# Row maxima turned on the Vector engine instead of through the PSUM ring, with the start-up order of loads, statistics and first products rearranged

A Trainium2 kernel in raw Bass, reviewed for correctness before it was run.

## The reference

~~~python
import numpy as np
import jax
import jax.numpy as jnp
def _softmax(x, axis=-1):
    return jax.nn.softmax(x, axis=axis)
def _gelu(x):
    return jax.nn.gelu(x, approximate=True)
def _silu(x):
    return jax.nn.silu(x)
def _sigmoid(x):
    return jax.nn.sigmoid(x)
def _layernorm(x, axis=-1, eps=1e-05):
    m = jnp.mean(x, axis=axis, keepdims=True)
    v = jnp.var(x, axis=axis, keepdims=True)
    return (x - m) / jnp.sqrt(v + eps)
def _scatter_add(tgt, idx, src, axis=0):
    return tgt.at[idx].add(src)
def _segment_sum(src, seg, n):
    return jax.ops.segment_sum(src, seg, n)
kernel_name = 'mk_prb_d1_jaxref_r4_d9dd17'
def setup_inputs(seed: int=0):
    np.random.seed(seed)
    _w = jnp.asarray
    def _L0_attn_setup():
        import jax, jax.numpy as jnp
        import numpy as np
        EMBED = 256
        HEADS = 16
        GQA_GROUPS = 2
        KV_HEADS = HEADS // GQA_GROUPS
        HEAD_DIM = EMBED // HEADS
        ALIBI_ALPHA = 1.0
        START_I = 0
        N, S = (2, 512)
        def _alibi_bias(q_len, k_len):
            i = jnp.arange(1, HEADS + 1, dtype=jnp.float32)
            slopes = jnp.exp2(-ALIBI_ALPHA * (i + START_I)).reshape(1, HEADS, 1, 1)
            t_q = jnp.arange(q_len, dtype=jnp.float32)
            t_k = jnp.arange(k_len, dtype=jnp.float32)
            dist = jnp.abs(t_q[:, None] - t_k[None, :])
            return -dist[None, None] * slopes
        key = jax.random.key(seed)
        ks = jax.random.split(key, 6)
        x = jax.random.normal(ks[0], (N, S, EMBED), dtype=jnp.float32)
        sc = 1.0 / np.sqrt(EMBED)
        Wq = jax.random.normal(ks[1], (HEADS * HEAD_DIM, EMBED), dtype=jnp.float32) * sc
        Wk = jax.random.normal(ks[2], (KV_HEADS * HEAD_DIM, EMBED), dtype=jnp.float32) * sc
        Wv = jax.random.normal(ks[3], (KV_HEADS * HEAD_DIM, EMBED), dtype=jnp.float32) * sc
        Wo = jax.random.normal(ks[4], (EMBED, HEADS * HEAD_DIM), dtype=jnp.float32) * sc
        bo = jax.random.normal(ks[5], (EMBED,), dtype=jnp.float32) * 0.01
        return {'x': x, 'Wq': Wq, 'Wk': Wk, 'Wv': Wv, 'Wo': Wo, 'bo': bo}
    _L0_attn_in = _L0_attn_setup()
    def _L0_ffn_setup():
        import jax, jax.numpy as jnp
        import numpy as np
        B, S, IN, OUT = (4, 2048, 256, 256)
        EPS = 1e-06
        def _xla_quantized_matmul(x2d, weight_q, weight_scale):
            amax = jnp.max(jnp.abs(x2d), axis=-1, keepdims=True)
            x_scale = jnp.maximum(amax, EPS) / 127.0
            x_q = jnp.clip(jnp.round(x2d / x_scale), -128, 127).astype(jnp.int8)
            acc = jax.lax.dot_general(x_q, weight_q, (((1,), (1,)), ((), ())), preferred_element_type=jnp.int32)
            return acc.astype(jnp.float32) * x_scale * weight_scale[None, :]
        key = jax.random.key(seed)
        k1, k2, k3, k4 = jax.random.split(key, 4)
        x = jax.random.normal(k1, (B, S, IN), dtype=jnp.float32)
        weight_q = jax.random.randint(k2, (OUT, IN), -128, 128, dtype=jnp.int32).astype(jnp.int8)
        weight_scale = jax.random.uniform(k3, (OUT,), dtype=jnp.float32, minval=0.001, maxval=0.01)
        bias = jax.random.normal(k4, (OUT,), dtype=jnp.float32) * 0.01
        return {'x': x, 'weight_q': weight_q, 'weight_scale': weight_scale, 'bias': bias}
    _L0_ffn_in = _L0_ffn_setup()
    _d = {'L0_attn_x': _L0_attn_in['x'], 'L0_attn_Wq': _L0_attn_in['Wq'], 'L0_attn_Wk': _L0_attn_in['Wk'], 'L0_attn_Wv': _L0_attn_in['Wv'], 'L0_attn_Wo': _L0_attn_in['Wo'], 'L0_attn_bo': _L0_attn_in['bo'], 'L0_ffn_weight_q': _L0_ffn_in['weight_q'], 'L0_ffn_weight_scale': _L0_ffn_in['weight_scale'], 'L0_ffn_bias': _L0_ffn_in['bias']}
    _x0 = _d['L0_attn_x']
    _d['L0_attn_x'] = jax.random.normal(jax.random.fold_in(jax.random.key(seed), 1), (8, 1024, 256), dtype=_x0.dtype)
    del _x0
    return _d
def reference(L0_attn_x, L0_attn_Wq, L0_attn_Wk, L0_attn_Wv, L0_attn_Wo, L0_attn_bo, L0_ffn_weight_q, L0_ffn_weight_scale, L0_ffn_bias):
    def _L0_attn_ref(x, Wq, Wk, Wv, Wo, bo):
        import jax, jax.numpy as jnp
        import numpy as np
        EMBED = 256
        HEADS = 16
        GQA_GROUPS = 2
        KV_HEADS = HEADS // GQA_GROUPS
        HEAD_DIM = EMBED // HEADS
        ALIBI_ALPHA = 1.0
        START_I = 0
        N, S = (2, 512)
        def _alibi_bias(q_len, k_len):
            i = jnp.arange(1, HEADS + 1, dtype=jnp.float32)
            slopes = jnp.exp2(-ALIBI_ALPHA * (i + START_I)).reshape(1, HEADS, 1, 1)
            t_q = jnp.arange(q_len, dtype=jnp.float32)
            t_k = jnp.arange(k_len, dtype=jnp.float32)
            dist = jnp.abs(t_q[:, None] - t_k[None, :])
            return -dist[None, None] * slopes
        n, s, _ = x.shape
        q = (x @ Wq.T).reshape(n, s, HEADS, HEAD_DIM)
        k = (x @ Wk.T).reshape(n, s, KV_HEADS, HEAD_DIM)
        v = (x @ Wv.T).reshape(n, s, KV_HEADS, HEAD_DIM)
        k = jnp.repeat(k, GQA_GROUPS, axis=2)
        v = jnp.repeat(v, GQA_GROUPS, axis=2)
        energy = jnp.einsum('nqhd,nkhd->nhqk', q, k)
        energy = energy + _alibi_bias(s, s)
        attn = jax.nn.softmax(energy / jnp.sqrt(jnp.float32(HEAD_DIM)), axis=-1)
        out = jnp.einsum('nhqk,nkhd->nqhd', attn, v).reshape(n, s, HEADS * HEAD_DIM)
        return out @ Wo.T + bo
    def _L0_ffn_ref(x, weight_q, weight_scale, bias):
        import jax, jax.numpy as jnp
        import numpy as np
        B, S, IN, OUT = (4, 2048, 256, 256)
        EPS = 1e-06
        def _xla_quantized_matmul(x2d, weight_q, weight_scale):
            amax = jnp.max(jnp.abs(x2d), axis=-1, keepdims=True)
            x_scale = jnp.maximum(amax, EPS) / 127.0
            x_q = jnp.clip(jnp.round(x2d / x_scale), -128, 127).astype(jnp.int8)
            acc = jax.lax.dot_general(x_q, weight_q, (((1,), (1,)), ((), ())), preferred_element_type=jnp.int32)
            return acc.astype(jnp.float32) * x_scale * weight_scale[None, :]
        orig_shape = x.shape
        x2d = x.reshape(-1, orig_shape[-1])
        out = _xla_quantized_matmul(x2d, weight_q, weight_scale)
        out = out.reshape(*orig_shape[:-1], out.shape[-1])
        out = out + bias
        return out
    x = L0_attn_x
    xn = _layernorm(x, axis=-1)
    x = x + _L0_attn_ref(xn, L0_attn_Wq, L0_attn_Wk, L0_attn_Wv, L0_attn_Wo, L0_attn_bo) + _L0_ffn_ref(xn, L0_ffn_weight_q, L0_ffn_weight_scale, L0_ffn_bias)
    return x
_drawn_inputs = setup_inputs
def setup_inputs(seed=0):
    import zlib
    import numpy as np
    out = dict(_drawn_inputs(seed))
    spreads = {}
    factors = {'L0_attn_Wq': 3.98,
     'L0_attn_Wk': 3.882,
     'L0_attn_Wv': 3.261,
     'L0_attn_Wo': 3.259,
     'L0_attn_bo': 64.0,
     'L0_ffn_bias': 64.0}
    for name, (base, spread) in spreads.items():
        noise = np.random.default_rng([zlib.crc32(name.encode()), seed]).standard_normal(out[name].shape)
        drawn = base * np.exp(spread * noise) if base else spread * noise
        out[name] = jnp.asarray(drawn.astype(out[name].dtype))
    for name, factor in factors.items():
        out[name] = (out[name] * factor).astype(out[name].dtype)
    return out
~~~

## The kernel before

This version passed the check below.

Parts that the change does not touch are left out, as marked.

~~~python
from contextlib import ExitStack
import numpy as np
import concourse.bass as bass
import concourse.mybir as mybir
from concourse.alu_op_type import AluOpType as ALU
F32 = mybir.dt.float32
BF16 = mybir.dt.bfloat16
I8 = mybir.dt.int8
I32 = mybir.dt.int32
ACT = mybir.ActivationFunctionType
AX_X = mybir.AxisListType.X
P = 128
BATCH, SEQ, EMBED = 8, 1024, 256
HEADS, KV_HEADS, HEAD_DIM = 16, 8, 16
GROUP = HEADS // KV_HEADS
TOKENS = BATCH * SEQ
TILES = TOKENS // P
UNITS = BATCH * KV_HEADS
BLOCKS = SEQ // P
HALF = SEQ // 2
EC = EMBED // P
PARTS = 3
QK_CHUNKS = 3
STRIP = 32
STRIPS = P // STRIP
PAIRS = ((3, 0, 0, 0, 1), (2, 1, 0, 0, 1), (1, 2, 0, 0, 0))
SPLIT_ROWS = sum(p[0] for p in PAIRS) * HEAD_DIM
ALIBI_ROWS = 3 * BLOCKS
ROW_K = SPLIT_ROWS + ALIBI_ROWS
MAX_ROWS = 2
COL_K = ROW_K + MAX_ROWS
V_COLS = 32
MAXIMA = MAX_ROWS * GROUP * BLOCKS
LN_EPS = 1e-5
Q_EPS = 1e-6
Q_MAX = 127.0
ROUND = 12582912.0
SCALE = HEAD_DIM ** -0.5
PREP_AHEAD = 11
X_AHEAD = PREP_AHEAD + 5
PAIR = 2
TURNED = 4
NORMED = 3
TOKEN = 4
MEAN, VAR, RSTD, XINV = range(TOKEN)
SCALES = 8
OUT_BEHIND = 9
BANKS = 3
RING = 32
TURN = 32
QUARTER = SEQ // 4
LAST_PARTS = SEQ // QUARTER
PBUFS = 4
SETS = 4
SLOTS = 2 * BLOCKS
FIRST_PARTS = 4
FIRST_X = (0, 1, 4, 8, X_AHEAD)
FIRST_ROWS = 2 * len(PAIRS) + 1
def made_unit(t):
    return t - PREP_AHEAD + 1 + (t + 1) % PAIR
def projected_unit(t):
    return t + OUT_BEHIND - t % PAIR
def flags_of(u):
    pairs = u % PAIR == 1
# ... lines 65 to 83 left out
def ring_places():
    places = {}
    for u in range(UNITS):
        f = flags_of(u)
        for c in range(BLOCKS):
            items = [(u, c, e, h) for e in range(GROUP) for h in range(2)]
            if c == 1:
                items += [(u, "outputs", t % PAIR) for t in f["proj"] or f["made"]]
                items += [(u, "qkv", t % PAIR) for t in f["made"]]
            if c == 5 and not f["last"]:
                items.insert(3, (u, "maxima"))
            for item in items:
                places[item] = len(places)
    return places
PLACE = ring_places()
SET_LOADS = (1 + GROUP) * len(PAIRS) + 1
WHOLE_SET = SET_LOADS + 1
def alibi_rows():
    tok = np.arange(SEQ)
    block, inside = tok // P, tok % P
    onehot = (block[None, :] == np.arange(BLOCKS)[:, None]).astype(np.float64)
    far = np.arange(BLOCKS)[:, None] - block[None, :]
    q = np.stack([2.0 ** -(1 + e) * np.concatenate([onehot, onehot, onehot * inside])
# ... lines 107 to 113 left out
    return [a.astype(np.dtype("bfloat16")) for a in (q, k, d)]
def last_weights(wo):
    rows = np.zeros((GROUP, LAST_PARTS, HEAD_DIM, LAST_PARTS, EMBED), dtype=wo.dtype)
    for j in range(LAST_PARTS):
        rows[:, j, :, j, :] = wo.T[EMBED - GROUP * HEAD_DIM:].reshape(GROUP, HEAD_DIM, EMBED)
    return rows.reshape(P, LAST_PARTS, EMBED)
def build(nc, x, x_t, wqk_t, wv_t, wo_t, wo_last_t, w8_t, w_scale, bias_attn, bias_lin, q_alibi, k_alibi, diag,
          eye, parts_dram, token_dram, att_dram, out):
    ctx = ExitStack()
    with ctx:
        def sb(name, shape, dt=F32):
            return ctx.enter_context(nc.sbuf_tensor(name, shape, dt))
        def sem(name):
            return ctx.enter_context(nc.semaphore(name))
# ... lines 128 to 164 left out
        q_set = sb("q_set", [P, SETS, GROUP, SEQ], BF16)
        near_bias = sb("near_bias", [P, KV_HEADS, GROUP * P], BF16)
        near = sb("near", [P, KV_HEADS, GROUP * P])
        v_unit = sb("v_unit", [P, 2, BLOCKS, V_COLS])
        row_max = sb("row_max", [P, 2, GROUP, BLOCKS])
        neg_max = sb("neg_max", [P, MAX_ROWS, GROUP * BLOCKS], BF16)
        neg_max_t = sb("neg_max_t", [MAXIMA, P], BF16)
        probs = sb("probs", [P, PBUFS, GROUP, SEQ])
        pv_turned = sb("pv_turned", [P, HALF])
        rsum = sb("rsum", [P, HALF // TURN])
        att_normed = sb("att_normed", [P, HALF // 2])
        att_unit = sb("att_unit", [P, HALF // 2])
        att_t = sb("att_t", [P, 2, EC, P])
        att_last = sb("att_last", [P, EC, SEQ])
        out_tile = sb("out_tile", [P, 2, EMBED])
        ps_row = [ctx.enter_context(nc.psum_tensor(f"ps_row{i}", [P, SEQ], F32)) for i in range(2)]
        ps_ring = [ctx.enter_context(nc.psum_tensor(f"ps_ring{i}", [P, HALF], F32))
                   for i in range(BANKS)]
        ps_pv = ctx.enter_context(nc.psum_tensor("ps_pv", [P, HALF], F32))
# ... lines 184 to 194 left out
            if t < PREP_AHEAD and t % FIRST_PARTS >= 2:
                return parts_more[:, t % 2, :, :]
            return parts[:, t % 2, :, :]
        early = [(ps_row[i][:, 0:HALF], ps_row[i][:, HALF:SEQ]) for i in range(2)]
        def ring_bank(*item):
            return ps_ring[PLACE[item] % BANKS][:, :]
        def max_turn(bank):
            return bank.bitcast(BF16)[0:MAXIMA, 0:P]
        first_v = ps_ring[0][:, 0:P]
        first_turned = ps_ring[1][:, :].bitcast(BF16)[:, 0:EMBED]
        first_lin = ps_pv[:, 0:EMBED]
        def turned_blocks():
            return pv_turned[:, :].rearrange("p (i k c) -> p i k c", i=2, c=TURN)
        def last_bank(t):
# ... lines 209 to 255 left out
        set_loaded = [sem(f"set_loaded{i}") for i in range(SETS)]
        v_unit_ready = sem("v_unit_ready")
        row_scores = sem("row_scores")
        row_max_found = sem("row_max_found")
        max_split = sem("max_split")
        max_turned = sem("max_turned")
        max_t_ready = sem("max_t_ready")
        ring_filled = sem("ring_filled")
        ring_freed = sem("ring_freed")
        near_loaded = sem("near_loaded")
        near_ready = sem("near_ready")
        weighted = sem("weighted")
        pv_done = sem("pv_done")
# ... lines 269 to 281 left out
        CONSTS = 16 * 4
        FIRST_BOTH = min(t for t in range(PREP_AHEAD, TILES) if flags_of(made_unit(t))["proj"])
        ALIBI = 16
# ... lines 285 to 287 left out
        def wait_filled(eng, *item):
            eng.wait_ge(ring_filled, PLACE[item] + 1)
        def wait_freed(eng, *item):
            eng.wait_ge(ring_freed, PLACE[item] + 1)
        def wait_lin_kept(eng, t):
            u = made_unit(t)
# ... lines 294 to 317 left out
        def _(sp):
# ... lines 319 to 328 left out
            def wait_parts(tiles, par):
# ... lines 330 to 332 left out
                for t in (PREP_AHEAD, PREP_AHEAD + 1):
                    wait(sp, parts_stored[t % 2], 16 * len(range(t, tiles, 2)))
            def load_set(u, slot):
                g, tok = u % KV_HEADS, (u // KV_HEADS) * SEQ
                def rows(dst, chunk, row, pick, loaded=set_loaded[slot]):
                    at = 0
                    for n, q_part, q_step, k_part, k_step in PAIRS:
# ... lines 340 to 342 left out
                        if not step:
                            src = src.broadcast_to([HEAD_DIM, n, SEQ])
                        sp.dma_start(dst[at:at + n * HEAD_DIM, :], src).then_inc(loaded, 16)
                        at += n * HEAD_DIM
                pairs = KV_HEADS // (QK_CHUNKS - 1)
# ... lines 348 to 352 left out
                if u >= SETS - 1:
                    load_alibi(u, slot)
            def load_alibi(u, slot):
                g = u % KV_HEADS
                sp.dma_start(k_set[SPLIT_ROWS:COL_K, slot, :],
                             k_alibi[bass.ds(g, 1), :, :].rearrange("a r s -> (a r) s")).then_inc(
                                 first_rows_loaded if u == 0 else set_loaded[slot], 16)
            def place_max(u, slot):
                if u == 0:
                    sp.wait_ge(max_t_ready, 1)
                else:
                    wait_freed(sp, u - 1, "maxima")
                sp.dma_start(q_set[ROW_K:COL_K, slot, :, :].rearrange(
                    "m e (a r) -> m (e a) r", r=P),
                    neg_max_t[:, :]).then_inc(set_loaded[slot], 16)
            def store_att(u):
                wait(sp, att_unit_ready, u + 1)
                for e in range(GROUP):
                    dst = att_dram[bass.ds((u % KV_HEADS * GROUP + e) * HEAD_DIM, HEAD_DIM),
                                   bass.ds(u // KV_HEADS * SEQ, SEQ)]
                    sp.dma_start(dst.rearrange("d (j n) -> j d n", n=QUARTER),
# ... lines 374 to 395 left out
            sp.dma_start(wv[:, :, :], wv_t.rearrange("(c p) n -> p c n", p=P)).then_inc(wv_loaded, 16)
            for u in range(SETS - 1):
                load_alibi(u, u)
            sp.dma_start(q_set[SPLIT_ROWS:ROW_K, :, :, :].rearrange("r s e n -> r s (e n)"),
                         q_alibi.rearrange("r e n -> r (e n)").unsqueeze(1).broadcast_to(
                             [ALIBI_ROWS, SETS, GROUP * SEQ])).then_inc(alibi_loaded, 16)
            sp.dma_start(near_bias[:, :, :], diag.rearrange("g p n -> p g n")).then_inc(
                near_loaded, 16)
            def load_xt(t):
                if t >= PREP_AHEAD + TURNED:
                    sp.wait_ge(xt_shifted, t - TURNED - PREP_AHEAD + 1)
                sp.dma_start(xt[:, t % TURNED, :, :], x_t[:, t * P:(t + 1) * P].rearrange(
                    "(c p) n -> p c n", p=P)).then_inc(xt_loaded[t % 2], 16)
            def store_token(t):
# ... lines 410 to 416 left out
                sp.dma_start(token_b[:, t % 2, :, :].rearrange("p n j -> p (n j)"),
                             token_dram[t:t + 1, :, :].rearrange("a n j -> a (n j)").broadcast_to(
                                 [P, TOKEN * P])).then_inc(token_loaded[t % 2], 16)
            def next_x(t):
                wait(sp, x_loaded, 16 * (t - X_AHEAD))
                load_x(t)
            for t in range(3):
                store_parts(t, t % 2)
            for dst, src in ((wscale, w_scale), (bias, bias_attn), (bias2, bias_lin)):
                sp.dma_start(dst[:, :], src.unsqueeze(0).broadcast_to([P, EMBED])).then_inc(
                    consts_loaded, 16)
            store_parts(3, 1)
            sp.dma_start(wo[:, :, :], wo_t.rearrange("(c p) n -> p c n", p=P)).then_inc(
                consts_loaded, 16)
            sp.dma_start(wo_last[:, :, :], wo_last_t).then_inc(wo_last_loaded, 16)
            for t in range(4, BLOCKS):
                store_parts(t, t % 2)
            wait_parts(BLOCKS, 0)
            load_set(0, 0)
            for t in range(BLOCKS, PREP_AHEAD):
                store_parts(t, t % 2)
            for u in range(1, SETS - 1):
                load_set(u, u)
            for t in (PREP_AHEAD, PREP_AHEAD + 1):
                load_xt(t)
            store_token(PREP_AHEAD)
            load_token(PREP_AHEAD)
            place_max(0, 0)
            def unit(u, f):
# ... lines 446 to 493 left out
        def _(pool):
            pool.memset(half_pow[:, :], -0.5).then_inc(consts_made, 1)
            pool.memset(v_unit[:, :, :, HEAD_DIM + 1:V_COLS], 0.0).then_inc(consts_made, 1)
            pool.memset(v_unit[:, :, :, HEAD_DIM:HEAD_DIM + 1], 1.0).then_inc(consts_made, 1)
            pool.wait_ge(consts_made, 3)
            def find_rstd(t, par):
                wait(pool, stats_ready, 2 * (t + 1))
                wait(pool, xn_ready, t - 1)
                pool.tensor_scalar(var[:, par:par + 1], token_of(t)[:, VAR:VAR + 1], LN_EPS,
                                   1.0, ALU.add, ALU.mult).then_inc(rstd_ready, 1)
                wait(pool, rstd_ready, 2 * t + 1)
                pool.tensor_tensor(token_of(t)[:, RSTD:RSTD + 1], var[:, par:par + 1],
                                   half_pow[:, :], ALU.pow).then_inc(rstd_ready, 1)
            def find_low(t, par):
                wait(pool, middle_ready, t + 1)
                pool.tensor_tensor(parts_of(t)[:, 2, :], rest[:, par, :], parts_of(t)[:, 1, :],
                                   ALU.subtract).then_inc(low_ready, 1)
            def add_linear(t, linear, ready, count):
                here = base[:, t % RING, :]
                pool.tensor_tensor(here, here, bias[:, :], ALU.add).then_inc(ready, 1)
                wait(pool, ready, 2 * count + 1)
                pool.tensor_tensor(here, here, linear, ALU.add).then_inc(ready, 1)
            def weigh_first_linear(t):
                here = lin_first[:, t, :]
                pool.wait_ge(first_lin_ready, t + 1)
                pool.tensor_tensor(here, here, wscale[:, :], ALU.mult).then_inc(
                    first_lin_weighted, 1)
            def add_first_linear(t):
                pool.wait_ge(first_lin_weighted, t + 1)
                add_linear(t, lin_first[:, t, :], first_base_ready, t)
            def quantise(t):
                pool.wait_ge(first_scale_ready, 2 if t < BLOCKS else 4)
                wait(pool, xq_ready, 2 * t)
                pool.tensor_scalar(xround[:, :], xn_of(t), token_of(t)[:, XINV:XINV + 1], ROUND,
# ... lines 528 to 531 left out
                                   ALU.min).then_inc(xq_ready, 1)
            def gather_v(u, par):
                wait(pool, pv_done, BLOCKS * (u - 1))
                src = v_all[:, bass.ds((u // KV_HEADS) % (RING // BLOCKS) * BLOCKS, BLOCKS),
                            bass.ds(u % KV_HEADS * HEAD_DIM, HEAD_DIM)]
                pool.tensor_copy(v_unit[:, par, :, 0:HEAD_DIM], src).then_inc(v_unit_ready, 1)
            for t in range(3):
                find_rstd(t, t % 2)
            for t in range(PREP_AHEAD):
                if t + 3 < PREP_AHEAD:
                    find_rstd(t + 3, (t + 3) % 2)
                find_low(t, t % 2)
            for t in (PREP_AHEAD, PREP_AHEAD + 1):
                find_rstd(t, t % 2)
            for t in range(PREP_AHEAD):
                quantise(t)
            pool.wait_ge(consts_loaded, CONSTS)
            pool.tensor_tensor(bias[:, :], bias[:, :], bias2[:, :], ALU.add).then_inc(
                consts_made, 1)
            pool.wait_ge(consts_made, 4)
            pool.wait_ge(v_kept, BLOCKS)
            gather_v(0, 0)
            pool.wait_ge(near_ready, 1)
            pool.wait_ge(qkv_made, PREP_AHEAD)
            pool.wait_ge(lin_made, PREP_AHEAD)
            def weigh_near(u, c):
                wait_freed(pool, u, c, GROUP - 1, 1)
                here = probs[:, c % PBUFS, :, c * P:(c + 1) * P]
                pool.tensor_tensor(here, here, near[:, u % KV_HEADS, :].rearrange(
                    "p (e n) -> p e n", e=GROUP), ALU.mult).then_inc(weighted, 1)
            def split_max(u):
                pool.wait_ge(row_max_found, BLOCKS * GROUP * (u + 1))
                if u >= 2:
                    wait_filled(pool, u - 2, "maxima")
                maxima = row_max[:, u % 2, :, :].rearrange("p e a -> p (e a)")
                pool.tensor_copy(neg_max[:, 0, :], maxima).then_inc(max_split, 1)
                pool.wait_ge(max_split, 2 * u + 1)
                pool.tensor_tensor(neg_max[:, 1, :], maxima, neg_max[:, 0, :],
                                   ALU.subtract).then_inc(max_split, 1)
            def over_chunks(t, what):
                return token_b[:, t % 2, :, what].unsqueeze(1).broadcast_to([P, EC, P])
# ... lines 573 to 589 left out
            def round_turned(t):
                pool.wait_ge(xt_scaled, t - PREP_AHEAD + 1)
                wait(pool, xq_t_ready, t)
                pool.tensor_scalar(xround[:, :], xt_step[:, 1, :, :].rearrange("p c n -> p (c n)"),
                                   Q_MAX, ROUND, ALU.min, ALU.add).then_inc(xt_rounded, 1)
# ... lines 595 to 683 left out
        def _(dve):
# ... lines 685 to 710 left out
            def find_largest(t, par):
                dve.wait_ge(xn_ready, t + 1)
                dve.tensor_reduce(amax[:, par, :], xn[:, t % NORMED, :], AX_X, ALU.max,
                                  apply_absolute_value=True).then_inc(xscale_ready, 1)
            def find_scale(t, par):
# ... lines 716 to 722 left out
                dve.reciprocal(token[:, t % SCALES, XINV:XINV + 1], xscale[:, t % SCALES, :]).then_inc(xscale_ready, 1)
            def find_rest(t, par, bank):
                dve.wait_ge(high_ready, t + 1)
                wait(dve, low_ready, t - 1)
                dve.tensor_tensor(rest[:, par, :], bank[:, 0:QK_CHUNKS * P], parts_of(t)[:, 0, :],
                                  ALU.subtract).then_inc(rest_ready, 1)
            def first_stats(t):
                if t in FIRST_X:
                    dve.wait_ge(first_x_loaded[FIRST_X.index(t)], 16)
# ... lines 732 to 734 left out
            dve.wait_ge(eye_loaded, 16)
            dve.tensor_copy(eye_b[:, :], eye_f[:, :]).then_inc(w8_ready, 1)
            first_stats(1)
            normalise(1, 1)
            first_stats(2)
            find_first_largest(0)
            find_first_largest(1)
            for t in range(PREP_AHEAD):
                if t + 2 < PREP_AHEAD:
                    normalise(t + 2, t % 2)
                if t + 3 < PREP_AHEAD:
                    first_stats(t + 3)
                if t + 2 < PREP_AHEAD:
                    find_first_largest(t + 2)
                find_rest(t, t % 2, early[t % 2][1])
                if t == BLOCKS - 2:
                    find_first_scales(0, BLOCKS, 0)
            find_first_scales(BLOCKS, PREP_AHEAD, 2)
            dve.wait_ge(w8_loaded, 16)
            dve.tensor_copy(w8[:, :, :], w8_words[:, :, :].bitcast(I8)).then_inc(w8_ready, 1)
            def reduce_block(u, par, e, qb):
                dve.wait_ge(row_scores, BLOCKS * (GROUP * u + e) + qb + 1)
                if e == 0 and qb == 0:
                    wait(dve, max_split, 2 * (u - 1))
                dve.tensor_reduce(row_max[:, par, e, qb:qb + 1], ps_row[qb % 2][:, :], AX_X,
                                  ALU.max, negate=True).then_inc(row_max_found, 1)
            def split_first_max():
                dve.wait_ge(row_max_found, BLOCKS * GROUP)
                maxima = row_max[:, 0, :, :].rearrange("p e a -> p (e a)")
                dve.tensor_copy(neg_max[:, 0, :], maxima).then_inc(max_split, 1)
                dve.wait_ge(max_split, 1)
                dve.tensor_tensor(neg_max[:, 1, :], maxima, neg_max[:, 0, :],
                                  ALU.subtract).then_inc(max_split, 1)
            t = PREP_AHEAD
            find_stats(t, t % 2)
            normalise(t, t % 2)
            find_largest(t, t % 2)
            find_scale(t, t % 2)
            find_stats(t + 1, (t + 1) % 2)
            for e in range(GROUP):
                for qb in range(BLOCKS):
                    reduce_block(0, 0, e, qb)
            split_first_max()
            for qb in range(BLOCKS):
                reduce_block(1, 1, 0, qb)
            def turn_pv(u):
                dve.wait_ge(pv_done, BLOCKS * (u + 1))
                wait(dve, norm_done, u)
                dve.transpose(pv_turned[:, :], ps_pv[:, :]).then_inc(pv_read, 1)
            def find_rsum(u):
# ... lines 785 to 801 left out
                wait(dve, att_stored, 16 * GROUP * u)
                dve.transpose(att_unit[:, :], att_normed[:, :]).then_inc(att_unit_ready, 1)
            def unit(u, f):
                apart = f["prev"] and u % PAIR == 0
                at_sums, at_norm = (5, BLOCKS) if apart else (3, 3)
                for c in range(BLOCKS):
                    for i in (2 * c, 2 * c + 1):
                        if i < BLOCKS and f["row_heads"] >= 1:
                            reduce_block(u + 1, (u + 1) % 2, 1, i)
                        if i >= BLOCKS and f["row_heads"] >= 2:
                            reduce_block(u + 2, u % 2, 0, i - BLOCKS)
                        if i == 2 and f["prev"]:
                            turn_pv(u - 1)
# ... lines 815 to 842 left out
        def _(act):
            def keep_xn_t(t, bank):
                act.wait_ge(xn_turned, t + 1)
                act.activation(xn_t_first[:, t, :, :].rearrange("p c n -> p (c n)"),
                               bank[:, 0:EMBED], ACT.Copy).then_inc(xn_t_ready, 1)
            def find_high(t, bank):
                act.wait_ge(qkv_made, t + 1)
                wait_stored(act, t)
                act.activation(parts_of(t)[:, 0, :], bank[:, 0:QK_CHUNKS * P],
                               ACT.Copy).then_inc(high_ready, 1)
            def find_middle(t, par):
                act.wait_ge(rest_ready, t + 1)
                act.activation(parts_of(t)[:, 1, :], rest[:, par, :], ACT.Copy).then_inc(
                    middle_ready, 1)
            for t in range(2):
                keep_xn_t(t, early[t % 2][0])
            for t in range(PREP_AHEAD):
                find_high(t, early[t % 2][1])
                if t + 2 < PREP_AHEAD:
                    keep_xn_t(t + 2, early[t % 2][0])
                find_middle(t, t % 2)
            act.wait_ge(near_loaded, 16)
            act.activation(near[:, :, :].rearrange("p g n -> p (g n)"),
                           near_bias[:, :, :].rearrange("p g n -> p (g n)"), ACT.Exp,
                           scale=SCALE).then_inc(near_ready, 1)
            def keep_xq_t(t):
                act.wait_ge(xq_turned, t + 1)
                wait(act, lin_made, t - 1)
                act.activation(xq_t[:, t % 2, :, :].rearrange("p c n -> p (c n)"),
                               first_turned, ACT.Copy).then_inc(xq_t_ready, 1)
            def keep_v(t):
                act.wait_ge(v_made, t + 1)
                act.activation(v_all[:, t % RING, :], first_v,
                               ACT.Copy).then_inc(v_kept, 1)
            def keep_first_lin(t):
                act.wait_ge(lin_made, t + 1)
                act.activation(lin_first[:, t, :], first_lin, ACT.Copy,
                               scale=xscale_first[:, t:t + 1]).then_inc(first_lin_ready, 1)
            def keep_first_max():
                act.wait_ge(max_turned, 1)
                act.activation(neg_max_t[:, :], max_turn(ps_ring[2][:, :]),
                               ACT.Copy).then_inc(max_t_ready, 1)
            for t in range(PREP_AHEAD + 2):
                if t == BLOCKS:
                    keep_first_max()
                if t < PREP_AHEAD:
                    keep_v(t)
                if 0 < t <= PREP_AHEAD:
                    keep_xq_t(t - 1)
                if t > 1:
                    keep_first_lin(t - 2)
            def exps(u, c, e, h):
# ... lines 895 to 897 left out
                act.activation(probs[:, c % PBUFS, e, h * HALF:(h + 1) * HALF],
                               ring_bank(u, c, e, h), ACT.Exp, scale=SCALE).then_inc(ring_freed, 1)
            def keep_qkv_whole(u, t):
                bank = ring_bank(u, "qkv", t % PAIR)
                wait_filled(act, u, "qkv", t % PAIR)
                act.activation(v_all[:, t % RING, :], bank[:, QK_CHUNKS * P:], ACT.Copy).then_inc(
                    v_kept, 1)
                act.wait_ge(low_ready, t - 1)
                act.activation(qk[:, t % 2, :], bank[:, 0:QK_CHUNKS * P], ACT.Copy).then_inc(
                    ring_freed, 1)
            def keep_outputs(u, f, k):
                bank = ring_bank(u, "outputs", k)
                wait_filled(act, u, "outputs", k)
                for t in f["made"]:
                    if t % PAIR == k:
                        wait(act, base_ready, 2 * (t - 1 - PREP_AHEAD))
                        act.activation(lin[:, t % 2, :], bank[:, 0:EMBED], ACT.Copy,
                                       scale=xscale[:, t % SCALES, :]).then_inc(
                                           lin_scaled if f["proj"] else ring_freed, 1)
                for t in f["proj"]:
                    if t % PAIR == k:
                        wait(act, out_ready, t - 1)
                        act.activation(proj[:, t % 2, :], bank[:, EMBED:2 * EMBED],
                                       ACT.Copy).then_inc(ring_freed, 1)
            def keep_maxima(u):
                wait_filled(act, u, "maxima")
                act.wait_ge(set_loaded[u % SETS], set_count(u, u % SETS, WHOLE_SET))
                act.activation(neg_max_t[:, :], max_turn(ring_bank(u, "maxima")),
                               ACT.Copy).then_inc(ring_freed, 1)
            def unit(u, f):
                for c in range(BLOCKS):
                    for e in range(GROUP):
                        for h in range(2):
                            if (c, e, h) == (5, 1, 1) and not f["last"]:
                                keep_maxima(u)
                            exps(u, c, e, h)
                    if c == 1:
                        for t in f["proj"] or f["made"]:
                            keep_outputs(u, f, t % PAIR)
                        for t in f["made"]:
                            keep_qkv_whole(u, t)
# ... lines 939 to 942 left out
        def _(pe):
            def turn_xn(t, bank):
                pe.wait_ge(xn_ready, t + 1)
                wait(pe, xn_t_ready, t - 1)
                for c in range(EC):
                    mm = pe.transpose(bank[:, c * P:(c + 1) * P], xn_of(t)[:, c * P:(c + 1) * P],
                                      eye_f[:, :])
                mm.then_inc(xn_turned, 1)
            def make_qk(t, bank):
                pe.wait_ge(xn_t_ready, t + 1)
                wait(pe, rest_ready, t - 1)
# ... lines 954 to 979 left out
            def make_first_lin(t):
                pe.wait_ge(xq_t_ready, t + 1)
                wait(pe, first_lin_ready, t)
                for c in range(EC):
                    mm = pe.matmul(first_lin, xq_t[:, t % 2, c, :], w8[:, c, :],
                                   start=(c == 0), stop=(c == EC - 1))
                mm.then_inc(lin_made, 1)
            def first_others(t):
                if t < PREP_AHEAD:
                    make_v(t)
# ... lines 990 to 993 left out
            def in_strips(to, weights, moving, start, stop):
# ... lines 995 to 997 left out
                return mm
            def row_block(u, slot, e, qb):
                wait(pe, row_max_found, BLOCKS * (GROUP * u + e) + qb - 1)
                q = q_set[0:ROW_K, slot, e, qb * P:(qb + 1) * P]
                for h in range(2):
                    here = ps_row[qb % 2][:, h * HALF:(h + 1) * HALF]
                    mm = in_strips(here, q, k_set[0:ROW_K, slot, h * HALF:(h + 1) * HALF], True,
                                   True)
                mm.then_inc(row_scores, 1)
            def turn_max(u, bank):
                pe.wait_ge(max_split, 2 * (u + 1))
                return pe.transpose(max_turn(bank), neg_max[:, :, :].rearrange("p m a -> p (m a)"),
                                    eye_b[:, :])
            def wait_row_set(u, slot):
                pe.wait_ge(set_loaded[slot], set_count(u, slot, SET_LOADS))
            pe.wait_ge(rest_ready, PREP_AHEAD)
            pe.wait_ge(alibi_loaded, ALIBI)
            pe.wait_ge(first_rows_loaded, 16 * FIRST_ROWS)
            pe.wait_ge(wv_loaded, 16)
            pe.wait_ge(w8_ready, 2)
            for e in range(GROUP):
                if e == GROUP - 1:
                    wait_row_set(0, 0)
                for qb in range(BLOCKS):
                    row_block(0, 0, e, qb)
                    if qb % 2 == 1:
                        first_others((e * BLOCKS + qb) // 2)
            wait_row_set(1, 1)
            for qb in range(BLOCKS):
                row_block(1, 1, 0, qb)
                if qb == 1:
                    turn_max(0, ps_ring[2][:, :]).then_inc(max_turned, 1)
                if qb % 2 == 1:
                    first_others((GROUP * BLOCKS + qb) // 2)
            first_others(PREP_AHEAD + 1)
            pe.wait_ge(max_t_ready, 1)
            pe.wait_ge(first_lin_ready, PREP_AHEAD)
            pe.wait_ge(consts_loaded, CONSTS)
            def take_bank(*item):
                wait(pe, ring_freed, PLACE[item] - BANKS + 1)
                return ring_bank(*item)
            def col_half(u, c, e, h):
                bank, slot = take_bank(u, c, e, h), u % SETS
                in_strips(bank, k_set[0:COL_K, slot, c * P:(c + 1) * P],
                          q_set[0:COL_K, slot, e, h * HALF:(h + 1) * HALF], True, True).then_inc(
                              ring_filled, 1)
            def pv_block(u, par, c):
                pe.wait_ge(weighted, BLOCKS * u + c + 1)
                if c == 0:
                    wait(pe, pv_read, u)
                    pe.wait_ge(v_unit_ready, u + 1)
                for j in range(4):
                    mm = pe.matmul(ps_pv[32 * j:32 * j + 32, :], v_unit[:, par, c, :],
                                   probs[:, c % PBUFS, j // 2, (j % 2) * HALF:(j % 2 + 1) * HALF],
                                   start=(c == 0), stop=(c == BLOCKS - 1))
                mm.then_inc(pv_done, 1)
            def ahead_row_block(u, f, i):
                if i < BLOCKS and f["row_heads"] >= 1:
                    row_block(u + 1, (u + 1) % SETS, 1, i)
                if i >= BLOCKS and f["row_heads"] >= 2:
                    if i == BLOCKS:
                        wait_row_set(u + 2, (u + 2) % SETS)
                    row_block(u + 2, (u + 2) % SETS, 0, i - BLOCKS)
                slots = i // 2 + (u - UNITS + 2) * BLOCKS - BLOCKS // 2
# ... lines 1062 to 1071 left out
            def qkv_whole(u, t):
# ... lines 1073 to 1078 left out
                for c in range(EC):
                    mm = pe.matmul(bank[:, QK_CHUNKS * P:], xn_t[:, t % TURNED, c, :], wv[:, c, :],
                                   start=(c == 0), stop=(c == EC - 1))
                mm.then_inc(ring_filled, 1)
            def outputs(u, f, k):
                bank = take_bank(u, "outputs", k)
                for t in f["made"]:
                    if t % PAIR == k:
                        pe.wait_ge(xq_t_ready, t + 1)
                        for c in range(EC):
                            mm = pe.matmul(bank[:, 0:EMBED], xq_t[:, t % TURNED, c, :], w8[:, c, :],
                                           start=(c == 0), stop=(c == EC - 1))
                for t in f["proj"]:
                    if t % PAIR == k:
                        pe.wait_ge(att_t_loaded[t % 2], 16 * (t // 2 + 1))
                        for c in range(EC):
                            mm = pe.matmul(bank[:, EMBED:2 * EMBED], att_t[:, t % 2, c, :],
                                           wo[:, c, :], start=(c == 0), stop=(c == EC - 1))
                mm.then_inc(ring_filled, 1)
            def unit(u, f):
                for c in range(BLOCKS):
                    if c == 0:
                        pe.wait_ge(set_loaded[u % SETS], set_count(u, u % SETS, WHOLE_SET))
                    col_half(u, c, 0, 0)
                    col_half(u, c, 0, 1)
                    ahead_row_block(u, f, 2 * c)
                    col_half(u, c, 1, 0)
                    if c == 5 and not f["last"]:
                        turn_max(u + 1, take_bank(u, "maxima")).then_inc(ring_filled, 1)
                    if c >= 2:
                        pv_block(u, u % 2, c - 2)
                    elif f["prev"]:
                        pv_block(u - 1, (u - 1) % 2, BLOCKS - 2 + c)
                    col_half(u, c, 1, 1)
                    ahead_row_block(u, f, 2 * c + 1)
# ... lines 1114 to 1122 left out
            for i in range(3, BLOCKS):
                project_last(1, P - GROUP * HEAD_DIM, i)
            pe.wait_ge(wo_last_loaded, 16)
            pe.wait_ge(att_unit_ready, UNITS)
            for b in range(BLOCKS // 2):
# ... lines 1128 to 1132 left out
def kernel(**inputs):
# ... lines 1134 to 1156 left out
    aps = [nc.dram_tensor(n, a.shape, mybir.dt.from_np(a.dtype), kind="ExternalInput").ap()
           for n, a in arrays.items()]
    parts_dram = nc.dram_tensor("parts_dram", (P, PARTS, QK_CHUNKS * TOKENS), BF16).ap()
    token_dram = nc.dram_tensor("token_dram", (TILES, P, TOKEN), F32).ap()
    att_dram = nc.dram_tensor("att_dram", (EMBED, TOKENS), F32).ap()
    out = nc.dram_tensor("out", (TOKENS, EMBED), F32, kind="ExternalOutput").ap()
# ... lines 1163 to 1166 left out
~~~

## The change

The change takes the transposition of the split row maxima off TensorE, the PSUM ring and ScalarE. VectorE now does it as four 32×32 blocks, and four small DMAs place the blocks in the two maxima rows of `q_set`. The start-up is tightened as well: statistics run four tiles ahead, constants and `near_bias` load after the parts that the first set needs, and the early V and linear products are spread over the first row blocks by `OTHERS_BEHIND`. PE enters unit 0 once the two shared ring banks are free, and leaves the wait for the `ps_pv` bank to the first PV product.

~~~diff
--- before.py
+++ after.py
@@ -29,9 +29,8 @@
 ROW_K = SPLIT_ROWS + ALIBI_ROWS
 MAX_ROWS = 2
 COL_K = ROW_K + MAX_ROWS
 V_COLS = 32
-MAXIMA = MAX_ROWS * GROUP * BLOCKS
 LN_EPS = 1e-5
 Q_EPS = 1e-6
 Q_MAX = 127.0
 ROUND = 12582912.0
@@ -54,8 +53,9 @@
 SETS = 4
 SLOTS = 2 * BLOCKS
 FIRST_PARTS = 4
 FIRST_X = (0, 1, 4, 8, X_AHEAD)
+OTHERS_BEHIND = [1 + 22 * k // 12 for k in range(PREP_AHEAD + 2)]
 FIRST_ROWS = 2 * len(PAIRS) + 1
 def made_unit(t):
     return t - PREP_AHEAD + 1 + (t + 1) % PAIR
 def projected_unit(t):
@@ -89,16 +89,14 @@
             items = [(u, c, e, h) for e in range(GROUP) for h in range(2)]
             if c == 1:
                 items += [(u, "outputs", t % PAIR) for t in f["proj"] or f["made"]]
                 items += [(u, "qkv", t % PAIR) for t in f["made"]]
-            if c == 5 and not f["last"]:
-                items.insert(3, (u, "maxima"))
             for item in items:
                 places[item] = len(places)
     return places
 PLACE = ring_places()
 SET_LOADS = (1 + GROUP) * len(PAIRS) + 1
-WHOLE_SET = SET_LOADS + 1
+WHOLE_SET = SET_LOADS + P // TURN
 def alibi_rows():
     tok = np.arange(SEQ)
     block, inside = tok // P, tok % P
     onehot = (block[None, :] == np.arange(BLOCKS)[:, None]).astype(np.float64)
@@ -167,9 +165,9 @@
         near = sb("near", [P, KV_HEADS, GROUP * P])
         v_unit = sb("v_unit", [P, 2, BLOCKS, V_COLS])
         row_max = sb("row_max", [P, 2, GROUP, BLOCKS])
         neg_max = sb("neg_max", [P, MAX_ROWS, GROUP * BLOCKS], BF16)
-        neg_max_t = sb("neg_max_t", [MAXIMA, P], BF16)
+        neg_max_t = sb("neg_max_t", [P, TURN], BF16)
         probs = sb("probs", [P, PBUFS, GROUP, SEQ])
         pv_turned = sb("pv_turned", [P, HALF])
         rsum = sb("rsum", [P, HALF // TURN])
         att_normed = sb("att_normed", [P, HALF // 2])
@@ -197,10 +195,8 @@
             return parts[:, t % 2, :, :]
         early = [(ps_row[i][:, 0:HALF], ps_row[i][:, HALF:SEQ]) for i in range(2)]
         def ring_bank(*item):
             return ps_ring[PLACE[item] % BANKS][:, :]
-        def max_turn(bank):
-            return bank.bitcast(BF16)[0:MAXIMA, 0:P]
         first_v = ps_ring[0][:, 0:P]
         first_turned = ps_ring[1][:, :].bitcast(BF16)[:, 0:EMBED]
         first_lin = ps_pv[:, 0:EMBED]
         def turned_blocks():
@@ -258,9 +254,8 @@
         row_scores = sem("row_scores")
         row_max_found = sem("row_max_found")
         max_split = sem("max_split")
         max_turned = sem("max_turned")
-        max_t_ready = sem("max_t_ready")
         ring_filled = sem("ring_filled")
         ring_freed = sem("ring_freed")
         near_loaded = sem("near_loaded")
         near_ready = sem("near_ready")
@@ -357,15 +352,13 @@
                 sp.dma_start(k_set[SPLIT_ROWS:COL_K, slot, :],
                              k_alibi[bass.ds(g, 1), :, :].rearrange("a r s -> (a r) s")).then_inc(
                                  first_rows_loaded if u == 0 else set_loaded[slot], 16)
             def place_max(u, slot):
-                if u == 0:
-                    sp.wait_ge(max_t_ready, 1)
-                else:
-                    wait_freed(sp, u - 1, "maxima")
-                sp.dma_start(q_set[ROW_K:COL_K, slot, :, :].rearrange(
-                    "m e (a r) -> m (e a) r", r=P),
-                    neg_max_t[:, :]).then_inc(set_loaded[slot], 16)
+                sp.wait_ge(max_turned, u + 1)
+                for j in range(P // TURN):
+                    sp.dma_start(q_set[ROW_K:COL_K, slot, :, :].rearrange(
+                        "m e (a j r) -> m (e a) j r", j=P // TURN, r=TURN)[:, :, j, :],
+                        neg_max_t[j * TURN:(j + 1) * TURN, :]).then_inc(set_loaded[slot], 16)
             def store_att(u):
                 wait(sp, att_unit_ready, u + 1)
                 for e in range(GROUP):
                     dst = att_dram[bass.ds((u % KV_HEADS * GROUP + e) * HEAD_DIM, HEAD_DIM),
@@ -398,10 +391,8 @@
                 load_alibi(u, u)
             sp.dma_start(q_set[SPLIT_ROWS:ROW_K, :, :, :].rearrange("r s e n -> r s (e n)"),
                          q_alibi.rearrange("r e n -> r (e n)").unsqueeze(1).broadcast_to(
                              [ALIBI_ROWS, SETS, GROUP * SEQ])).then_inc(alibi_loaded, 16)
-            sp.dma_start(near_bias[:, :, :], diag.rearrange("g p n -> p g n")).then_inc(
-                near_loaded, 16)
             def load_xt(t):
                 if t >= PREP_AHEAD + TURNED:
                     sp.wait_ge(xt_shifted, t - TURNED - PREP_AHEAD + 1)
                 sp.dma_start(xt[:, t % TURNED, :, :], x_t[:, t * P:(t + 1) * P].rearrange(
@@ -419,25 +410,24 @@
                                  [P, TOKEN * P])).then_inc(token_loaded[t % 2], 16)
             def next_x(t):
                 wait(sp, x_loaded, 16 * (t - X_AHEAD))
                 load_x(t)
-            for t in range(3):
-                store_parts(t, t % 2)
-            for dst, src in ((wscale, w_scale), (bias, bias_attn), (bias2, bias_lin)):
-                sp.dma_start(dst[:, :], src.unsqueeze(0).broadcast_to([P, EMBED])).then_inc(
-                    consts_loaded, 16)
-            store_parts(3, 1)
-            sp.dma_start(wo[:, :, :], wo_t.rearrange("(c p) n -> p c n", p=P)).then_inc(
-                consts_loaded, 16)
-            sp.dma_start(wo_last[:, :, :], wo_last_t).then_inc(wo_last_loaded, 16)
-            for t in range(4, BLOCKS):
+            for t in range(BLOCKS):
                 store_parts(t, t % 2)
             wait_parts(BLOCKS, 0)
             load_set(0, 0)
             for t in range(BLOCKS, PREP_AHEAD):
                 store_parts(t, t % 2)
-            for u in range(1, SETS - 1):
-                load_set(u, u)
+            sp.dma_start(near_bias[:, :, :], diag.rearrange("g p n -> p g n")).then_inc(
+                near_loaded, 16)
+            load_set(1, 1)
+            for dst, src in ((wscale, w_scale), (bias, bias_attn), (bias2, bias_lin)):
+                sp.dma_start(dst[:, :], src.unsqueeze(0).broadcast_to([P, EMBED])).then_inc(
+                    consts_loaded, 16)
+            load_set(2, 2)
+            sp.dma_start(wo[:, :, :], wo_t.rearrange("(c p) n -> p c n", p=P)).then_inc(
+                consts_loaded, 16)
+            sp.dma_start(wo_last[:, :, :], wo_last_t).then_inc(wo_last_loaded, 16)
             for t in (PREP_AHEAD, PREP_AHEAD + 1):
                 load_xt(t)
             store_token(PREP_AHEAD)
             load_token(PREP_AHEAD)
@@ -497,9 +487,12 @@
             pool.memset(v_unit[:, :, :, HEAD_DIM:HEAD_DIM + 1], 1.0).then_inc(consts_made, 1)
             pool.wait_ge(consts_made, 3)
             def find_rstd(t, par):
                 wait(pool, stats_ready, 2 * (t + 1))
-                wait(pool, xn_ready, t - 1)
+                if t >= PREP_AHEAD:
+                    pool.wait_ge(xn_ready, t - 1)
+                elif t >= 2:
+                    pool.wait_ge(rstd_ready, 2 * (t - 1))
                 pool.tensor_scalar(var[:, par:par + 1], token_of(t)[:, VAR:VAR + 1], LN_EPS,
                                    1.0, ALU.add, ALU.mult).then_inc(rstd_ready, 1)
                 wait(pool, rstd_ready, 2 * t + 1)
                 pool.tensor_tensor(token_of(t)[:, RSTD:RSTD + 1], var[:, par:par + 1],
@@ -534,13 +527,13 @@
                 wait(pool, pv_done, BLOCKS * (u - 1))
                 src = v_all[:, bass.ds((u // KV_HEADS) % (RING // BLOCKS) * BLOCKS, BLOCKS),
                             bass.ds(u % KV_HEADS * HEAD_DIM, HEAD_DIM)]
                 pool.tensor_copy(v_unit[:, par, :, 0:HEAD_DIM], src).then_inc(v_unit_ready, 1)
-            for t in range(3):
+            for t in range(4):
                 find_rstd(t, t % 2)
             for t in range(PREP_AHEAD):
-                if t + 3 < PREP_AHEAD:
-                    find_rstd(t + 3, (t + 3) % 2)
+                if t + 4 < PREP_AHEAD:
+                    find_rstd(t + 4, t % 2)
                 find_low(t, t % 2)
             for t in (PREP_AHEAD, PREP_AHEAD + 1):
                 find_rstd(t, t % 2)
             for t in range(PREP_AHEAD):
@@ -560,10 +553,9 @@
                 pool.tensor_tensor(here, here, near[:, u % KV_HEADS, :].rearrange(
                     "p (e n) -> p e n", e=GROUP), ALU.mult).then_inc(weighted, 1)
             def split_max(u):
                 pool.wait_ge(row_max_found, BLOCKS * GROUP * (u + 1))
-                if u >= 2:
-                    wait_filled(pool, u - 2, "maxima")
+                pool.wait_ge(max_turned, u)
                 maxima = row_max[:, u % 2, :, :].rearrange("p e a -> p (e a)")
                 pool.tensor_copy(neg_max[:, 0, :], maxima).then_inc(max_split, 1)
                 pool.wait_ge(max_split, 2 * u + 1)
                 pool.tensor_tensor(neg_max[:, 1, :], maxima, neg_max[:, 0, :],
@@ -737,14 +729,15 @@
             first_stats(1)
             normalise(1, 1)
             first_stats(2)
             find_first_largest(0)
+            first_stats(3)
             find_first_largest(1)
             for t in range(PREP_AHEAD):
                 if t + 2 < PREP_AHEAD:
                     normalise(t + 2, t % 2)
-                if t + 3 < PREP_AHEAD:
-                    first_stats(t + 3)
+                if t + 4 < PREP_AHEAD:
+                    first_stats(t + 4)
                 if t + 2 < PREP_AHEAD:
                     find_first_largest(t + 2)
                 find_rest(t, t % 2, early[t % 2][1])
                 if t == BLOCKS - 2:
@@ -764,8 +757,15 @@
                 dve.tensor_copy(neg_max[:, 0, :], maxima).then_inc(max_split, 1)
                 dve.wait_ge(max_split, 1)
                 dve.tensor_tensor(neg_max[:, 1, :], maxima, neg_max[:, 0, :],
                                   ALU.subtract).then_inc(max_split, 1)
+            def turn_max(u):
+                dve.wait_ge(max_split, 2 * (u + 1))
+                if u > 0:
+                    slot = (u - 1) % SETS
+                    dve.wait_ge(set_loaded[slot], set_count(u - 1, slot, WHOLE_SET))
+                dve.transpose(neg_max_t[:, :], neg_max[:, :, :].rearrange("p m a -> p (m a)")).then_inc(
+                    max_turned, 1)
             t = PREP_AHEAD
             find_stats(t, t % 2)
             normalise(t, t % 2)
             find_largest(t, t % 2)
@@ -774,8 +774,9 @@
             for e in range(GROUP):
                 for qb in range(BLOCKS):
                     reduce_block(0, 0, e, qb)
             split_first_max()
+            turn_max(0)
             for qb in range(BLOCKS):
                 reduce_block(1, 1, 0, qb)
             def turn_pv(u):
                 dve.wait_ge(pv_done, BLOCKS * (u + 1))
@@ -804,8 +805,10 @@
             def unit(u, f):
                 apart = f["prev"] and u % PAIR == 0
                 at_sums, at_norm = (5, BLOCKS) if apart else (3, 3)
                 for c in range(BLOCKS):
+                    if c == 5 and not f["last"]:
+                        turn_max(u + 1)
                     for i in (2 * c, 2 * c + 1):
                         if i < BLOCKS and f["row_heads"] >= 1:
                             reduce_block(u + 1, (u + 1) % 2, 1, i)
                         if i >= BLOCKS and f["row_heads"] >= 2:
@@ -860,12 +863,8 @@
                 find_high(t, early[t % 2][1])
                 if t + 2 < PREP_AHEAD:
                     keep_xn_t(t + 2, early[t % 2][0])
                 find_middle(t, t % 2)
-            act.wait_ge(near_loaded, 16)
-            act.activation(near[:, :, :].rearrange("p g n -> p (g n)"),
-                           near_bias[:, :, :].rearrange("p g n -> p (g n)"), ACT.Exp,
-                           scale=SCALE).then_inc(near_ready, 1)
             def keep_xq_t(t):
                 act.wait_ge(xq_turned, t + 1)
                 wait(act, lin_made, t - 1)
                 act.activation(xq_t[:, t % 2, :, :].rearrange("p c n -> p (c n)"),
@@ -877,15 +876,14 @@
             def keep_first_lin(t):
                 act.wait_ge(lin_made, t + 1)
                 act.activation(lin_first[:, t, :], first_lin, ACT.Copy,
                                scale=xscale_first[:, t:t + 1]).then_inc(first_lin_ready, 1)
-            def keep_first_max():
-                act.wait_ge(max_turned, 1)
-                act.activation(neg_max_t[:, :], max_turn(ps_ring[2][:, :]),
-                               ACT.Copy).then_inc(max_t_ready, 1)
             for t in range(PREP_AHEAD + 2):
-                if t == BLOCKS:
-                    keep_first_max()
+                if t == BLOCKS - 1:
+                    act.wait_ge(near_loaded, 16)
+                    act.activation(near[:, :, :].rearrange("p g n -> p (g n)"),
+                                   near_bias[:, :, :].rearrange("p g n -> p (g n)"), ACT.Exp,
+                                   scale=SCALE).then_inc(near_ready, 1)
                 if t < PREP_AHEAD:
                     keep_v(t)
                 if 0 < t <= PREP_AHEAD:
                     keep_xq_t(t - 1)
@@ -918,19 +916,12 @@
                     if t % PAIR == k:
                         wait(act, out_ready, t - 1)
                         act.activation(proj[:, t % 2, :], bank[:, EMBED:2 * EMBED],
                                        ACT.Copy).then_inc(ring_freed, 1)
-            def keep_maxima(u):
-                wait_filled(act, u, "maxima")
-                act.wait_ge(set_loaded[u % SETS], set_count(u, u % SETS, WHOLE_SET))
-                act.activation(neg_max_t[:, :], max_turn(ring_bank(u, "maxima")),
-                               ACT.Copy).then_inc(ring_freed, 1)
             def unit(u, f):
                 for c in range(BLOCKS):
                     for e in range(GROUP):
                         for h in range(2):
-                            if (c, e, h) == (5, 1, 1) and not f["last"]:
-                                keep_maxima(u)
                             exps(u, c, e, h)
                     if c == 1:
                         for t in f["proj"] or f["made"]:
                             keep_outputs(u, f, t % PAIR)
@@ -1003,36 +994,30 @@
                     here = ps_row[qb % 2][:, h * HALF:(h + 1) * HALF]
                     mm = in_strips(here, q, k_set[0:ROW_K, slot, h * HALF:(h + 1) * HALF], True,
                                    True)
                 mm.then_inc(row_scores, 1)
-            def turn_max(u, bank):
-                pe.wait_ge(max_split, 2 * (u + 1))
-                return pe.transpose(max_turn(bank), neg_max[:, :, :].rearrange("p m a -> p (m a)"),
-                                    eye_b[:, :])
             def wait_row_set(u, slot):
                 pe.wait_ge(set_loaded[slot], set_count(u, slot, SET_LOADS))
             pe.wait_ge(rest_ready, PREP_AHEAD)
             pe.wait_ge(alibi_loaded, ALIBI)
             pe.wait_ge(first_rows_loaded, 16 * FIRST_ROWS)
             pe.wait_ge(wv_loaded, 16)
             pe.wait_ge(w8_ready, 2)
+            def first_row_block(u, e, qb):
+                row_block(u, u, e, qb)
+                at = (GROUP * u + e) * BLOCKS + qb
+                if at in OTHERS_BEHIND:
+                    first_others(OTHERS_BEHIND.index(at))
             for e in range(GROUP):
                 if e == GROUP - 1:
                     wait_row_set(0, 0)
                 for qb in range(BLOCKS):
-                    row_block(0, 0, e, qb)
-                    if qb % 2 == 1:
-                        first_others((e * BLOCKS + qb) // 2)
+                    first_row_block(0, e, qb)
             wait_row_set(1, 1)
             for qb in range(BLOCKS):
-                row_block(1, 1, 0, qb)
-                if qb == 1:
-                    turn_max(0, ps_ring[2][:, :]).then_inc(max_turned, 1)
-                if qb % 2 == 1:
-                    first_others((GROUP * BLOCKS + qb) // 2)
-            first_others(PREP_AHEAD + 1)
-            pe.wait_ge(max_t_ready, 1)
-            pe.wait_ge(first_lin_ready, PREP_AHEAD)
+                first_row_block(1, 0, qb)
+            pe.wait_ge(v_kept, PREP_AHEAD)
+            pe.wait_ge(xq_t_ready, PREP_AHEAD)
             pe.wait_ge(consts_loaded, CONSTS)
             def take_bank(*item):
                 wait(pe, ring_freed, PLACE[item] - BANKS + 1)
                 return ring_bank(*item)
@@ -1045,8 +1030,10 @@
                 pe.wait_ge(weighted, BLOCKS * u + c + 1)
                 if c == 0:
                     wait(pe, pv_read, u)
                     pe.wait_ge(v_unit_ready, u + 1)
+                    if u == 0:
+                        pe.wait_ge(first_lin_ready, PREP_AHEAD)
                 for j in range(4):
                     mm = pe.matmul(ps_pv[32 * j:32 * j + 32, :], v_unit[:, par, c, :],
                                    probs[:, c % PBUFS, j // 2, (j % 2) * HALF:(j % 2 + 1) * HALF],
                                    start=(c == 0), stop=(c == BLOCKS - 1))
@@ -1102,10 +1089,8 @@
                     col_half(u, c, 0, 0)
                     col_half(u, c, 0, 1)
                     ahead_row_block(u, f, 2 * c)
                     col_half(u, c, 1, 0)
-                    if c == 5 and not f["last"]:
-                        turn_max(u + 1, take_bank(u, "maxima")).then_inc(ring_filled, 1)
                     if c >= 2:
                         pv_block(u, u % 2, c - 2)
                     elif f["prev"]:
                         pv_block(u - 1, (u - 1) % 2, BLOCKS - 2 + c)
~~~

## The check

The check is the build for the chip, then a run in the instruction-level simulator with its race detector on. The run must end, and the outputs must be finite and agree with the reference within bounds. The ways it can end:

A. it passes
B. a data race: two accesses to the same memory (SBUF, PSUM or DRAM) that nothing orders, a PSUM bank conflict among them
C. a semaphore race: a wait that different increments can meet, or an increment or clear that is not ordered with a wait and can change what the wait sees
D. deadlock or hang: instructions wait on each other for ever, whether the build finds the cycle, the simulator stops, or the run times out
E. NaN or inf turns up in an output or on the way
F. wrong values: finite, but they differ from the reference by more than the check allows
G. a read of memory that was never written or still holds another tile's data, or an access out of bounds
H. the build refuses the kernel: no space, an operand or instruction that the hardware rules do not allow, or a check of the builder such as low-precision accumulation
I. the chip stops the program with an error

## The review, before the run

**Layout of the turned maxima.** `neg_max` flattens to column m·16 + e·8 + a. A blockwise transpose of [128, 32] puts block j at partitions 32j to 32j+31, with the row inside the block on the free axis. `place_max` writes "m e (a j r) -> m (e a) j r" at fixed j, so partition (m, e, a) and column r land at token a·128 + j·32 + r. Stride e = 1024 = 8·128, so (e a) merges. Four DMAs of 2·16·32 elements cover all 2·2·1024, and no byte stays unwritten. The old DMA already paired a 3-D destination with a 2-D source. Both sides are bf16, so nothing is cast.

**`neg_max`.**
- `split_max(u)` writes it after `pool.wait_ge(max_turned, u)`, so transpose u−1 has read it.
- `turn_max(u)` reads it after `max_split` reaches 2(u+1), which needs both halves of the split.

**`neg_max_t`.** VectorE overwrites it only after `set_loaded[slot]` reaches the whole count of set u−1, and that count includes all four placing DMAs. SP reads it after `max_turned >= u + 1`.

**`set_loaded`.**
- `WHOLE_SET` becomes 10 + 4 = 14, matching four increments of 16. `set_count` is not shown; it must scale by `WHOLE_SET`.
- `wait_row_set` uses `SET_LOADS`. The placing DMAs follow the row scores of that set, so they cannot satisfy it early.
- Reloading a slot comes after the PE has finished that unit, which cannot outrun the new VectorE wait.

**`q_set` slot reuse.** `place_max` no longer waits on `ring_freed`. `max_turned` follows VectorE's `row_scores` waits, so earlier PE reads are still ordered before it. `load_set` for the slot also precedes it on SP.

**Ring.** The "maxima" item leaves `ring_places`, PE, ACT, SP and Pool together. PE order (0,0), (0,1), (1,0), (1,1) matches the list. 63 items go, a multiple of `BANKS`, so the last unit keeps its banks.

**Deadlock at c == 5.** This is the place that deserves the least trust. VectorE now stops before block i=10 until Pool has split unit u+1.
- That split needs 16(u+2) maxima, all found by i=7 (c=3).
- PE needs reduce i=8 for block 10 and i=9 for block 11. It stalls only at block 12, so exps through c=5 still flow to Pool.
- In the old code PE waited on the same split after `col_half(u, 5, 1, 0)`, so Pool reached it without anything later in PE's order. The remaining risk is a hidden Pool wait on VectorE work at i=10.

**Banks at start.**
- `ps_ring[0]` (`first_v`) is covered by `v_kept >= 11`.
- `ps_ring[1]` (`first_turned`) is covered by `xq_t_ready >= 11`.
- `ps_ring[2]` has no early user now.
- `ps_pv` (`first_lin`) is covered by `first_lin_ready >= 11` in `pv_block` at u = 0, c = 0, its first use.

**`OTHERS_BEHIND`.** It is 1, 2, 4, 6, 8, 10, 12, 13, 15, 17, 19, 21, 23. These are thirteen distinct values inside 0..23, so `first_others` 0 to 12 each run once, in order. ACT keeps the same sequence. Its `near_loaded` wait at t = 7 depends only on SP reaching a load behind stores that are already fed.

**`find_rstd`.** `var[:, par]` is read only by the Pool `pow` two tiles back, and `rstd_ready >= 2(t−1)` covers that. From tile 11 the old wait stays. VectorE calls `first_stats` for 0, 1, 2, 3, then 4 to 10 in order. Pool trip t needs statistics t+4, which VectorE issues in its trip t before `find_rest(t)`. VectorE needs only Pool trip t−2. There is no cycle.

**Loads moved on SP.** `near_bias`, the constants and `wo` are each still waited on by full count (16 and 64) before use. Nothing ahead of them on SP waits for their consumers.

**Build rules and numerics.** The Trainium skill's VectorE page lists a 32×32 block transpose with bf16 timings, and the kernel already transposes this way in fp32. [128, 32] fits. The values moved are the same bits. The four placing DMAs interleave within a row but share no byte, so only a detector working with bounding ranges would object.

A 0.82, B 0.06, C 0.02, D 0.05, E 0.005, F 0.015, G 0.01, H 0.015, I 0.005.

Forecast: A

## The result

The version passed the check. It also gave the right result on a Trainium2 chip.

## Why

The check passed and the chip gave the right result. The account below is read from the code. No run with any of these lines removed is shown, so every "slip" is not run.

**The wait of VectorE at c == 5.**
- In VectorE's order, `turn_max(u + 1)` stands at the top of trip c = 5, before reductions i = 10 and 11. It waits for `max_split` to reach 2(u+2).
- Pool's split of set u+1 waits for `row_max_found` at 16(u+2). The start leaves 24 maxima (16 for unit 0, 8 for unit 1), and each unit adds one per i while `row_heads` allows both heads. At unit u the count before i = 0 is therefore 16u+24, and it reaches 16u+32 at i = 7, in trip c = 3.
- So VectorE has already made every maximum that this split waits for. PE's block i waits for the reductions up to i−2, so VectorE's wait does not hold back blocks 10 and 11.
- Slip: at c == 3 the call would stand before i = 6 and 7. VectorE would then wait for Pool, and Pool for reductions behind VectorE's own wait.

**`neg_max` and `neg_max_t`.**
- Pool rewrites `neg_max` only after `pool.wait_ge(max_turned, u)`, so the preceding transpose has read it.
- VectorE rewrites `neg_max_t` only after `dve.wait_ge(set_loaded[slot], set_count(u - 1, slot, WHOLE_SET))`, so the DMAs that read the old contents have finished.
- This holds because `WHOLE_SET = SET_LOADS + P // TURN` counts all four placing DMAs: 10 + 4 = 14.
- That risks reading unplaced maxima, and overwriting blocks still being read.

**The layout of the maxima.** The transpose works on 32×32 blocks, so block j holds tokens 32j to 32j+31 of every 128-token block, with (m, e, a) on its 32 partitions. The destination view "m (e a) j r" at fixed j puts them at a·128 + j·32 + r. One plain copy of [128, 32] would have scrambled the tokens.

**The reused `q_set` rows.** `place_max` waits on `max_turned` alone. That transpose follows reductions that waited on `row_scores` from row blocks PE issued after the old unit's column products.

**Banks at the start.**
- `ps_ring[0]` and `ps_ring[1]` are released by `pe.wait_ge(v_kept, PREP_AHEAD)` and `pe.wait_ge(xq_t_ready, PREP_AHEAD)`. ACT's loop makes exactly 11 of each.
- `ps_pv` served as `first_lin`. PE may fill ring banks early, but `pv_block` at u = 0, c = 0 still has `pe.wait_ge(first_lin_ready, PREP_AHEAD)`.
- Slip: dropping that line along with the earlier wait would leave the order to the `ring_freed` waits of `take_bank` and to the `weighted` wait, which rest on exponentials that ACT issues after its last `keep_first_lin`. The order would then be indirect, resting on ACT's own program order, with no wait that names the bank.

**`OTHERS_BEHIND`.** The values are 1, 2, 4, 6, 8, 10, 12, 13, 15, 17, 19, 21 and 23: thirteen distinct points within the 24 row blocks. A repeated value would be lost to `.index`, and a value above 23 would never be reached. Either way ACT would wait for a product that never came.

**`find_rstd`.** `var[:, par]` is reused two tiles later. `pool.wait_ge(rstd_ready, 2 * (t - 1))` means the `pow` of tile t−2 has finished. A target one lower would cover only that tile's first instruction.

**Not settled.** `set_count`, `flags_of`, `last_bank` and the order inside the Pool and SP `unit` bodies are left out. That they fit the new counts follows from the pass, not from a reading. How much margin VectorE's wait leaves, and whether the new order is faster, is not shown.

## On a chip

A simulator pass leaves open whether the real timing of engines and DMAs meets an ordering gap; by the skill's PSUM page the hardware neither arbitrates nor stalls when two engines touch one bank and quadrant at once. Here the chip's right result is stated above, which speaks for that run and not for every timing.

## The review in hindsight

The forecast was right. The deciding step was the count at c == 5: "That split needs 16(u+2) maxima, all found by i=7 (c=3)", together with the point that PE stalls only at block 12. That closed the printed part of the new cycle at c == 5; the Pool `unit` body is left out. Following `WHOLE_SET` into VectorE's wait, and working the transpose layout out to token a·128 + j·32 + r, answered the next two questions as far as the printed code goes.

One step rests on less than it sounds. "63 items go, a multiple of `BANKS`, so the last unit keeps its banks" takes it that only the final unit is marked last; `flags_of` is left out. Banks looked up through `PLACE` move together in any case, but `last_bank` is left out too, so whether anything depends on the multiple of three is not shown. The review did state openly that `set_count` must scale by `WHOLE_SET` and that a hidden Pool wait remained possible. The one doubt about a race that the review put in words was the interleaved placing DMAs, which share no byte and drew no complaint.

## What to carry to other kernels

When a step moves from one engine to another, write down what the old path waited for and find the line that gives the same order on the new path, for both the buffer read and the buffer written. When one DMA becomes several, follow the count into every wait that uses it. When an in-order engine gains a wait in mid-loop, count whether all that the awaited engine needs from the waiter lies earlier in the waiter's own order. When a combined wait is loosened, check that each bank it protected still has a wait before its first new write.
